# Attention row-max round trip through DRAM: issuing engine, split into store and load, and the semaphore containers

A Trainium2 kernel in raw Bass, reviewed for correctness before it was run.

## The reference

~~~python
import numpy as np
import jax
import jax.numpy as jnp
def _softmax(x, axis=-1):
    return jax.nn.softmax(x, axis=axis)
def _gelu(x):
    return jax.nn.gelu(x, approximate=True)
def _silu(x):
    return jax.nn.silu(x)
def _sigmoid(x):
    return jax.nn.sigmoid(x)
def _layernorm(x, axis=-1, eps=1e-05):
    m = jnp.mean(x, axis=axis, keepdims=True)
    v = jnp.var(x, axis=axis, keepdims=True)
    return (x - m) / jnp.sqrt(v + eps)
def _scatter_add(tgt, idx, src, axis=0):
    return tgt.at[idx].add(src)
def _segment_sum(src, seg, n):
    return jax.ops.segment_sum(src, seg, n)
kernel_name = 'mk_seq_preln_d2_jaxref_r8_0a0efd'
def setup_inputs(seed: int=0):
    np.random.seed(seed)
    _w = jnp.asarray
    def _L0_attn_setup():
        import jax, jax.numpy as jnp
        import numpy as np
        D_MODEL = 128
        NHEAD = 16
        HEAD_DIM = D_MODEL // NHEAD
        SCALE = float(np.sqrt(HEAD_DIM))
        key = jax.random.key(seed)
        ks = jax.random.split(key, 6)
        B, T = (2, 256)
        x = jax.random.normal(ks[0], (B, T, D_MODEL), dtype=jnp.float32)
        s = 1.0 / np.sqrt(D_MODEL)
        qkv_w = jax.random.uniform(ks[1], (3 * D_MODEL, D_MODEL), jnp.float32, -s, s)
        qkv_b = jax.random.uniform(ks[2], (3 * D_MODEL,), jnp.float32, -s, s)
        out_w = jax.random.uniform(ks[3], (D_MODEL, D_MODEL), jnp.float32, -s, s)
        out_b = jax.random.uniform(ks[4], (D_MODEL,), jnp.float32, -s, s)
        decay_alpha = jnp.full((NHEAD,), 0.1, dtype=jnp.float32)
        return {'x': x, 'qkv_w': qkv_w, 'qkv_b': qkv_b, 'out_w': out_w, 'out_b': out_b, 'decay_alpha': decay_alpha}
    _L0_attn_in = _L0_attn_setup()
    def _L0_ffn_setup():
        import jax, jax.numpy as jnp
        import numpy as np
        D_MODEL = 128
        key = jax.random.key(seed)
        k_x, k_w, k_a1, k_a2 = jax.random.split(key, 4)
        x = jax.random.normal(k_x, (4, 256, D_MODEL), dtype=jnp.float32)
        weight = jax.random.normal(k_w, (D_MODEL, D_MODEL), dtype=jnp.float32) * 0.02
        aux_weight1 = jax.random.normal(k_a1, (D_MODEL, D_MODEL), dtype=jnp.float32) * 0.02
        aux_weight2 = jax.random.normal(k_a2, (D_MODEL, D_MODEL), dtype=jnp.float32) * 0.02
        bias = jnp.zeros((D_MODEL,), dtype=jnp.float32)
        return {'x': x, 'weight': weight, 'aux_weight1': aux_weight1, 'aux_weight2': aux_weight2, 'bias': bias}
    _L0_ffn_in = _L0_ffn_setup()
    def _L1_attn_setup():
        import jax, jax.numpy as jnp
        import numpy as np
        import math
        B, S, D = (4, 256, 128)
        H = 16
        HD = D // H
        DL = 32
        LAMBDA_DECAY = 0.01
        key = jax.random.key(seed)
        ks = jax.random.split(key, 8)
        sc = lambda fan_in: 1.0 / math.sqrt(fan_in)
        return {'x': jax.random.normal(ks[0], (B, S, D), dtype=jnp.float32), 'W_q': jax.random.normal(ks[1], (D, D), dtype=jnp.float32) * sc(D), 'W_k': jax.random.normal(ks[2], (D, D), dtype=jnp.float32) * sc(D), 'W_v': jax.random.normal(ks[3], (D, D), dtype=jnp.float32) * sc(D), 'W_o': jax.random.normal(ks[4], (D, D), dtype=jnp.float32) * sc(D), 'W_down_kv': jax.random.normal(ks[5], (D, DL), dtype=jnp.float32) * sc(D), 'W_up_k': jax.random.normal(ks[6], (DL, D), dtype=jnp.float32) * sc(DL), 'W_up_v': jax.random.normal(ks[7], (DL, D), dtype=jnp.float32) * sc(DL)}
    _L1_attn_in = _L1_attn_setup()
    def _L1_ffn_setup():
        import jax, jax.numpy as jnp
        import numpy as np
        import math
        D_IN = 128
        FEATURES = (512, 512, 128)
        BATCH, SEQ = (8, 256)
        def _conn_dense(kernel_bool, x):
            w = jnp.where(kernel_bool, jnp.float32(1.0), jnp.float32(-1.0))
            return x @ w
        key = jax.random.key(seed)
        kx, kk0, kk1, kk2 = jax.random.split(key, 4)
        x = jax.random.normal(kx, (BATCH, SEQ, D_IN), dtype=jnp.float32)
        k0 = jax.random.randint(kk0, (2 * D_IN, FEATURES[0]), 0, 2).astype(jnp.bool_)
        k1 = jax.random.randint(kk1, (FEATURES[0], FEATURES[1]), 0, 2).astype(jnp.bool_)
        k2 = jax.random.randint(kk2, (FEATURES[1], FEATURES[2]), 0, 2).astype(jnp.bool_)
        s0 = jnp.asarray(1.0 / math.sqrt(2 * D_IN), dtype=jnp.float32)
        s1 = jnp.asarray(1.0 / math.sqrt(FEATURES[0]), dtype=jnp.float32)
        s2 = jnp.asarray(1.0 / math.sqrt(FEATURES[1]), dtype=jnp.float32)
        return {'x': x, 'k0': k0, 'k1': k1, 'k2': k2, 's0': s0, 's1': s1, 's2': s2}
    _L1_ffn_in = _L1_ffn_setup()
    _d = {'L0_attn_x': _L0_attn_in['x'], 'L0_attn_qkv_w': _L0_attn_in['qkv_w'], 'L0_attn_qkv_b': _L0_attn_in['qkv_b'], 'L0_attn_out_w': _L0_attn_in['out_w'], 'L0_attn_out_b': _L0_attn_in['out_b'], 'L0_attn_decay_alpha': _L0_attn_in['decay_alpha'], 'L0_ffn_weight': _L0_ffn_in['weight'], 'L0_ffn_aux_weight1': _L0_ffn_in['aux_weight1'], 'L0_ffn_aux_weight2': _L0_ffn_in['aux_weight2'], 'L0_ffn_bias': _L0_ffn_in['bias'], 'L1_attn_W_q': _L1_attn_in['W_q'], 'L1_attn_W_k': _L1_attn_in['W_k'], 'L1_attn_W_v': _L1_attn_in['W_v'], 'L1_attn_W_o': _L1_attn_in['W_o'], 'L1_attn_W_down_kv': _L1_attn_in['W_down_kv'], 'L1_attn_W_up_k': _L1_attn_in['W_up_k'], 'L1_attn_W_up_v': _L1_attn_in['W_up_v'], 'L1_ffn_k0': _L1_ffn_in['k0'], 'L1_ffn_k1': _L1_ffn_in['k1'], 'L1_ffn_k2': _L1_ffn_in['k2'], 'L1_ffn_s0': _L1_ffn_in['s0'], 'L1_ffn_s1': _L1_ffn_in['s1'], 'L1_ffn_s2': _L1_ffn_in['s2']}
    _x0 = _d['L0_attn_x']
    _d['L0_attn_x'] = jax.random.normal(jax.random.fold_in(jax.random.key(seed), 1), (8, 256, 128), dtype=_x0.dtype)
    del _x0
    return _d
def reference(L0_attn_x, L0_attn_qkv_w, L0_attn_qkv_b, L0_attn_out_w, L0_attn_out_b, L0_attn_decay_alpha, L0_ffn_weight, L0_ffn_aux_weight1, L0_ffn_aux_weight2, L0_ffn_bias, L1_attn_W_q, L1_attn_W_k, L1_attn_W_v, L1_attn_W_o, L1_attn_W_down_kv, L1_attn_W_up_k, L1_attn_W_up_v, L1_ffn_k0, L1_ffn_k1, L1_ffn_k2, L1_ffn_s0, L1_ffn_s1, L1_ffn_s2):
    def _L0_attn_ref(x, qkv_w, qkv_b, out_w, out_b, decay_alpha):
        import jax, jax.numpy as jnp
        import numpy as np
        D_MODEL = 128
        NHEAD = 16
        HEAD_DIM = D_MODEL // NHEAD
        SCALE = float(np.sqrt(HEAD_DIM))
        B, T, D = x.shape
        qkv = x @ qkv_w.T + qkv_b
        qkv = qkv.reshape(B, T, 3, NHEAD, HEAD_DIM).transpose(2, 0, 3, 1, 4)
        q, k, v = (qkv[0], qkv[1], qkv[2])
        logits = jnp.einsum('bhqd,bhkd->bhqk', q, k) / SCALE
        pos = jnp.arange(T, dtype=jnp.float32)
        dist = jnp.abs(pos[None, :] - pos[:, None])
        alpha = jax.nn.softplus(decay_alpha)
        logits = logits - alpha[:, None, None] * dist[None]
        attn = jax.nn.softmax(logits, axis=-1)
        out = jnp.einsum('bhqk,bhkd->bhqd', attn, v)
        out = out.transpose(0, 2, 1, 3).reshape(B, T, D)
        out = out @ out_w.T + out_b
        return out
    def _L0_ffn_ref(x, weight, aux_weight1, aux_weight2, bias):
        import jax, jax.numpy as jnp
        import numpy as np
        D_MODEL = 128
        h = jnp.einsum('btc,cd->btd', x, weight)
        h = jnp.einsum('btc,cd->btd', h, aux_weight1)
        h = jnp.einsum('btc,cd->btd', h, aux_weight2)
        return jnp.tanh(h + bias)
    def _L1_attn_ref(x, W_q, W_k, W_v, W_o, W_down_kv, W_up_k, W_up_v):
        import jax, jax.numpy as jnp
        import numpy as np
        import math
        B, S, D = (4, 256, 128)
        H = 16
        HD = D // H
        DL = 32
        LAMBDA_DECAY = 0.01
        b, s, d = x.shape
        q = x @ W_q
        k = x @ W_k
        v = x @ W_v
        latent_kv = (k + v) @ W_down_kv
        k_rec = (latent_kv @ W_up_k).reshape(b, s, H, HD).transpose(0, 2, 1, 3)
        v_rec = (latent_kv @ W_up_v).reshape(b, s, H, HD).transpose(0, 2, 1, 3)
        qh = q.reshape(b, s, H, HD).transpose(0, 2, 1, 3)
        scores = jnp.einsum('bhqd,bhkd->bhqk', qh, k_rec) / math.sqrt(d)
        t = jnp.arange(s, dtype=jnp.float32)
        decay = jnp.exp(-LAMBDA_DECAY * jnp.abs(t[:, None] - t[None, :]))
        scores = scores * decay[None, None, :, :]
        attn = jax.nn.softmax(scores, axis=-1)
        out = jnp.einsum('bhqk,bhkd->bhqd', attn, v_rec)
        out = out.transpose(0, 2, 1, 3).reshape(b, s, d)
        return out @ W_o
    def _L1_ffn_ref(x, k0, k1, k2, s0, s1, s2):
        import jax, jax.numpy as jnp
        import numpy as np
        import math
        D_IN = 128
        FEATURES = (512, 512, 128)
        BATCH, SEQ = (8, 256)
        def _conn_dense(kernel_bool, x):
            w = jnp.where(kernel_bool, jnp.float32(1.0), jnp.float32(-1.0))
            return x @ w
        h = jnp.concatenate([x, -x], axis=-1)
        h = s0 * _conn_dense(k0, h)
        h = jax.nn.relu(h) * 2
        h = s1 * _conn_dense(k1, h)
        h = jax.nn.relu(h) * 2
        h = s2 * _conn_dense(k2, h)
        return h
    x = L0_attn_x
    x = x + _L0_attn_ref(_layernorm(x, axis=-1), L0_attn_qkv_w, L0_attn_qkv_b, L0_attn_out_w, L0_attn_out_b, L0_attn_decay_alpha)
    x = x + _L0_ffn_ref(_layernorm(x, axis=-1), L0_ffn_weight, L0_ffn_aux_weight1, L0_ffn_aux_weight2, L0_ffn_bias)
    x = x + _L1_attn_ref(_layernorm(x, axis=-1), L1_attn_W_q, L1_attn_W_k, L1_attn_W_v, L1_attn_W_o, L1_attn_W_down_kv, L1_attn_W_up_k, L1_attn_W_up_v)
    x = x + _L1_ffn_ref(_layernorm(x, axis=-1), L1_ffn_k0, L1_ffn_k1, L1_ffn_k2, L1_ffn_s0, L1_ffn_s1, L1_ffn_s2)
    return x
_drawn_inputs = setup_inputs
def setup_inputs(seed=0):
    import zlib
    import numpy as np
    out = dict(_drawn_inputs(seed))
    spreads = {'L0_attn_decay_alpha': (0.10000000149011612, 0.6), 'L0_ffn_bias': (0.0, 0.1)}
    factors = {'L0_ffn_weight': 4.954, 'L0_ffn_aux_weight1': 4.862, 'L0_ffn_aux_weight2': 4.932}
    for name, (base, spread) in spreads.items():
        noise = np.random.default_rng([zlib.crc32(name.encode()), seed]).standard_normal(out[name].shape)
        drawn = base * np.exp(spread * noise) if base else spread * noise
        out[name] = jnp.asarray(drawn.astype(out[name].dtype))
    for name, factor in factors.items():
        out[name] = (out[name] * factor).astype(out[name].dtype)
    return out
~~~

## The kernel before

This version passed the check below.

Parts that the change does not touch are left out, as marked.

~~~python
from contextlib import ExitStack
import concourse.bass as bass
from concourse import mybir
F32 = mybir.dt.float32
F16 = mybir.dt.float16
I32 = mybir.dt.int32
U32 = mybir.dt.uint32
U8 = mybir.dt.uint8
ACT = mybir.ActivationFunctionType
ALU = mybir.AluOpType
AX = mybir.AxisListType
P = 128
B, T, D = 8, 256, 128
H, HD = 16, 8
QT = T // P
HALF = H // 2
FEAT = 512
NC4 = B * T // 512
EPS = 1e-5
LAMBDA = 0.01
SPLIT_ROWS = 4 * HD
ROW_MAX = 96
ROW_POS = 97
K_SCORE, K_DIAG, K_OFF = 96, 97, 101
NP_RING = 8
NEG_BIG = -3.0e38
ORDER = [HALF * r + 2 * j + e for r in range(2) for e in range(2) for j in range(4)]
def build(nc, a):
    ctx = ExitStack()
    with ctx:
        program(nc, ctx, a)
def program(nc, ctx, a):
    def sb(name, shape, dt=F32):
        return ctx.enter_context(nc.sbuf_tensor(name, shape, dt))
    def sem(name):
        return ctx.enter_context(nc.semaphore(name))
    def need(eng, semaphore, value):
        if value > 0:
            eng.wait_ge(semaphore, value)
    x_sb = sb("x_sb", [P, B * QT, D])
    ident = sb("ident", [P, P])
    w0_raw = sb("w0_raw", [P, 4, D])
    ffn0_raw = sb("ffn0_raw", [P, 3, D])
    w1_raw = sb("w1_raw", [P, 4, D])
# ... lines 45 to 84 left out
    w_ff2 = sb("w_ff2", [P, 4, D], F16)
    stack = sb("stack", [P, 2, 4, H, T], F16)
    vpad = sb("vpad", [P, 2, QT, H, 32])
    probs = sb("probs", [P, NP_RING, QT, T])
    red_out = sb("red_out", [P, 4, T], F16)
    xf = sb("xf", [P, 4, T])
    parts = sb("parts", [P, 2, 4, T], F16)
    stats = sb("stats", [P, QT, 6])
    mv = sb("mv", [P, QT, 2])
    vpe = sb("vpe", [P, QT])
    rstd = sb("rstd", [P, QT])
    xn = sb("xn", [P, QT, D])
    xn_t = sb("xn_t", [P, T])
    mx = sb("mx", [P, 2 * H])
    negmax = sb("negmax", [2 * HALF, 2, P], F16)
    acc_sb = sb("acc_sb", [P, 2 * T])
    rden = sb("rden", [P, 4, 8])
    att = sb("att", [P, QT, D])
    att_t = sb("att_t", [P, T])
    fstats = sb("fstats", [P, 4, 6])
# ... lines 105 to 111 left out
    fth = sb("fth", [P, 512])
    fx16 = sb("fx16", [P, 2, 512], F16)
    fr = probs[:, 0:4, :, :].rearrange("p s t c -> p s (t c)")
    fh = stack[:, 0, 0:2, :, :].rearrange("p v h t -> p (v h t)").rearrange("p (l a k n) -> p l a k n", l=2, a=2, k=4)
    outb = sb("outb", [P, 2, 512])
    bank = [ctx.enter_context(nc.psum_tensor(f"bank{i}", [P, 512], F32)) for i in range(8)]
    ps_score = bank[0:2]
    ps_main = bank[2:4]
    ps_alt = bank[4]
    ps_acc = bank[5]
    ps_m0 = bank[6]
    ps_m1 = bank[7]
    def dram(name, shape, dt=F16):
        return nc.dram_tensor(name, shape, dt, kind="Internal").ap()
    dq = [dram(f"dq{p}", [2, H, 2, HD, T]) for p in range(2)]
    dk = [dram(f"dk{p}", [2, 2, H, HD, T]) for p in range(2)]
    dmax = [dram(f"dmax{p}", [2, HALF, T]) for p in range(2)]
    dpos = dram("dpos", [2, H, T])
    x_d = a["L0_attn_x"].rearrange("b (t p) d -> p (b t) d", p=P)
    out_d = a["out"].rearrange("b (t p) d -> p (b t) d", p=P)
    ld_x = sem("ld_x")
    ld_w0 = sem("ld_w0")
    ld_w1 = sem("ld_w1")
    ld_bool = sem("ld_bool")
    ld_small = sem("ld_small")
    ld_alpha = sem("ld_alpha")
    al_zero = sem("al_zero")
    id_ready = sem("id_ready")
    iota_ready = sem("iota_ready")
    zero_ready = sem("zero_ready")
    zero1_ready = sem("zero1_ready")
    pe_setup = sem("pe_setup")
    act_setup = sem("act_setup")
    dve_setup = sem("dve_setup")
    act_tab = sem("act_tab")
    pos_st = sem("pos_st")
    pos_ld = sem("pos_ld")
    tables0 = sem("tables0")
    tables1 = sem("tables1")
    wff_ready = sem("wff_ready")
    x_done = sem("x_done")
    out_st = [sem("out_st0"), sem("out_st1")]
    class Layer:
        pass
    layers = []
    for n in range(2):
        L = Layer()
        L.n = n
        L.nv = 2 if n == 0 else 4
        for s in ("mean", "rstd", "xn", "xnT", "xnTe", "v", "ve", "qk", "xf", "hi", "lo", "wr", "rd", "rd2", "score",
                  "max", "main", "fix", "prob", "pv", "acc", "accT", "rden", "att", "attT", "attTe", "y", "cT", "cTe", "cwr", "crd",
                  "bias", "max0"):
            L.__dict__[s] = sem(f"L{n}_{s}")
        L.reads = 3 * L.nv
        L.scale = HD ** -0.5 if n == 0 else D ** -0.5
        layers.append(L)
    MAX_RD = [16, 32]
    def att_tensor(pe, L, i, par, score, prob, post, prep):
        opar = 1 - par
        s1 = L.n == 1
        xw = L.proj
        for s in range(H if score or prob or prep else 3):
            h = ORDER[s]
            half = s // HALF
            if score:
                if s % HALF == 0:
                    need(pe, L.rd if half == 0 else L.rd2, (i + 1) * (16 * L.reads))
                need(pe, L.max, 16 * i + s - 1)
                for t in range(QT):
                    mm = pe.matmul(ps_score[s % 2][:, t * T:(t + 1) * T],
                                   stack[0:K_SCORE, par, 0, h, t * P:(t + 1) * P],
                                   stack[0:K_SCORE, par, 1, h, :], start=True, stop=True)
                mm.then_inc(L.score, 1)
            if prob:
                c = 16 * i - 16 + s
                if s % HALF == 0:
                    need(pe, L.crd, (2 * i - 1 + half) * MAX_RD[L.n])
                need(pe, L.prob, c - 1)
                main = ps_main[s % 2]
                q, k = (lambda v, r, lo, hi: stack[0:r, opar, v, h, lo:hi]), (lambda v, r, t: stack[0:r, opar, v, h, t * P:(t + 1) * P])
                if not s1:
                    for t in range(QT):
                        o = 1 - t
                        d0 = t * T + t * P
                        pe.matmul(main[:, d0:d0 + P], k(1, K_DIAG, t), q(0, K_DIAG, t * P, t * P + P),
                                  start=True, stop=False)
                        pe.matmul(main[:, d0:d0 + P], dist16[:, :], al_id[:, 0, h, :], start=False, stop=False)
                        pe.matmul(main[:, d0:d0 + P], dist16[:, :], al_id[:, 1, h, :], start=False, stop=True)
                        f0 = t * T + o * P
                        mm = pe.matmul(main[:, f0:f0 + P], k(1, K_OFF, t), q(0, K_OFF, o * P, o * P + P),
                                       start=True, stop=True)
                    mm.then_inc(L.main, 1)
                else:
                    pe.matmul(main[:, 0:T], k(1, K_DIAG, 0), q(0, K_DIAG, 0, T), start=True, stop=True)
                    pe.matmul(main[:, T:2 * T], k(3, K_DIAG, 1), q(2, K_DIAG, 0, T), start=True, stop=True)
                    need(pe, L.fix, c)
                    pe.matmul(ps_alt[:, 0:P], k(3, K_DIAG, 0), q(2, K_DIAG, 0, P), start=True, stop=True)
                    pe.matmul(ps_alt[:, P:2 * P], k(1, K_DIAG, 1), q(0, K_DIAG, P, T), start=True,
                              stop=True).then_inc(L.main, 1)
            if s % 4 == 1 and (s > 1 and prob or s == 1 and post):
                g = (s // 4 - 1) % 4
                vb = opar if s > 1 else par
                if s > 1:
                    need(pe, L.prob, 16 * i - 16 + 4 * g + 4)
                    if g == 0:
                        need(pe, L.acc, i - 1)
                        need(pe, L.ve, i)
                else:
                    need(pe, L.prob, 16 * i - 16)
                r, e = g // 2, g % 2
                for t in range(QT):
                    for j in range(4):
                        hh = HALF * r + 2 * j + e
                        mm = pe.matmul(ps_acc[32 * j:32 * j + 32, r * T:(r + 1) * T],
                                       vpad[:, vb, t, hh, :], probs[:, (4 * g + j) % NP_RING, t, :],
                                       start=(e == 0 and t == 0), stop=(e == 1 and t == 1))
                mm.then_inc(L.pv, 1)
            if s == 1 and prob:
                need(pe, L.max, 16 * i)
                need(pe, x_done, L.x0 + i - 2)
                need(pe, L.cTe, 2 * i - 1)
                pe.transpose(ps_m0[0:16, 0:P], mx[:, 16:32], ident[:, :]).then_inc(L.cT, 1)
            if s == 3 and score:
                need(pe, L.xf, i + 1)
                need(pe, L.xnTe, i + 1)
                for t in range(QT):
                    mm = pe.matmul(ps_m1[:, t * D:(t + 1) * D], xn_t[:, t * P:(t + 1) * P], xw[:, 2, :],
                                   start=True, stop=True)
                mm.then_inc(L.v, 1)
            if s == 4 and prep:
                need(pe, L.xn, i + 2)
                need(pe, L.cTe, 2 * i)
                need(pe, L.xnTe, i + 1)
                for t in range(QT):
                    mm = pe.transpose(ps_m0[:, t * P:(t + 1) * P], xn[:, t, :], ident[:, :])
                mm.then_inc(L.xnT, 1)
            if post and (s == 5 if (score or prob) else s == 2):
                need(pe, L.acc, i - 1)
                if score:
                    need(pe, L.ve, i + 1)
                else:
                    need(pe, L.att, i - 2)
                for blk in range(4):
                    mm = pe.transpose(ps_m1[:, blk * P:(blk + 1) * P], acc_sb[:, blk * P:(blk + 1) * P], ident[:, :])
                mm.then_inc(L.accT, 1)
            if s == 7 and prep:
                need(pe, L.xnTe, i + 2)
                if post:
                    need(pe, L.att, i - 1)
                else:
                    need(pe, L.ve, i + 1)
                for w in range(2):
                    mm = pe.matmul(ps_m1[:, w * T:(w + 1) * T], xw[:, w, :], xn_t[:, :], start=True, stop=True)
                mm.then_inc(L.qk, 1)
            if post and (s == 8 if (score or prob) else s == 2):
                need(pe, L.att, i - 1)
                if prep:
                    need(pe, L.xnTe, i + 2)
                elif prob:
                    need(pe, L.cTe, 2 * i)
                need(pe, x_done, L.x0 + i - 2)
                for t in range(QT):
                    mm = pe.transpose(ps_m0[:, t * P:(t + 1) * P], att[:, t, :], ident[:, :])
                mm.then_inc(L.attT, 1)
            if s == 9 and score:
                need(pe, L.max, 16 * i + 8)
                if post:
                    need(pe, L.attTe, i - 1)
                elif prep:
                    need(pe, L.xnTe, i + 2)
                pe.transpose(ps_m0[0:16, 0:P], mx[:, 0:16], ident[:, :]).then_inc(L.cT, 1)
            if post and (s == 11 if (score or prob) else s == 2):
                need(pe, L.attTe, i - 1)
                if score:
                    need(pe, L.cTe, 2 * i + 1)
                for t in range(QT):
                    mm = pe.matmul(ps_m0[:, t * D:(t + 1) * D], att_t[:, t * P:(t + 1) * P], L.wo,
                                   start=True, stop=True)
                mm.then_inc(L.y, 1)
    def att_vector(dve, L, i, par, score, prob, post, prep):
        s1 = L.n == 1
        for s in range(H if score or prob or prep else 3):
            h = ORDER[s]
            if prob and s1:
                c = 16 * i - 16 + s
                need(dve, L.main, c + 1)
                diag = ps_main[s % 2][:, :].rearrange("p (a c) -> p a c", a=4)[:, 0:4:3, :]
                dve.copy_predicated(diag, masks[:, :, :].bitcast(U32),
                                    ps_alt[:, 0:2 * P].rearrange("p (a c) -> p a c", a=2)).then_inc(L.fix, 1)
            if score:
                need(dve, L.score, 16 * i + s + 1)
                if s % HALF == 0:
                    need(dve, L.cT, 2 * i - 1 + s // HALF)
                for t in range(QT):
                    tab = adist[:, h, :] if not s1 else ratio[:, :]
                    dve.tensor_tensor_reduce(
                        red_out[:, (2 * s + t) % 4, :], ps_score[s % 2][:, t * T:(t + 1) * T],
                        tab[:, (1 - t) * P:(1 - t) * P + T], 1.0, NEG_BIG, ALU.mult if s1 else ALU.add, ALU.max,
                        mx[:, 2 * h + t:2 * h + t + 1]).then_inc(L.max if t == 1 else L.max0, 1)
            if prep:
                n = i + 1
                if s == 0:
                    for t in range(QT):
                        dve.bn_stats(stats[:, t, :], x_sb[:, n * QT + t, :]).then_inc(L.mean, 1)
                if s == 1:
                    need(dve, L.mean, 4 * (n + 1) - 2)
                    need(dve, L.xn, n)
                    for t in range(QT):
                        dve.bn_aggr(mv[:, t, :], stats[:, t, :]).then_inc(L.mean, 1)
                if s == 3:
                    need(dve, L.rstd, 2 * (n + 1))
                    need(dve, L.xnT, n)
                    for t in range(QT):
                        ts = dve.tensor_scalar(xn[:, t, :], x_sb[:, n * QT + t, :], mv[:, t, 0:1], rstd[:, t:t + 1],
                                               ALU.subtract, ALU.mult)
                    ts.then_inc(L.xn, 1)
                if s == 8 and s1:
                    need(dve, L.qk, n + 1)
                    need(dve, L.lo, n)
                    for v in range(2):
                        tt = dve.tensor_tensor(xf[:, 2 * v:2 * v + 2, :], ps_m1[:, :].rearrange("p (a c) -> p a c", a=2),
                                               rowscale[:, 2 * v:2 * v + 2, :], ALU.mult)
                    tt.then_inc(L.xf, 1)
                if s == 9:
                    need(dve, L.xf, n + 1)
                    need(dve, L.wr, n * L.writes)
                    dve.tensor_copy(parts[:, 0, 0:L.nv, :], xf[:, 0:L.nv, :]).then_inc(L.hi, 1)
            if post:
                ns = 3 if not (score or prob) else None
                if s == (6 if ns is None else 2):
                    need(dve, L.accT, i - 1)
                    den = ps_m1[:, :].rearrange("p (b j c) -> p b j c", b=4, c=16)
                    dve.reciprocal(rden[:, :, :], den[:, :, :, HD]).then_inc(L.rden, 1)
                    need(dve, L.rden, i - 1)
                    need(dve, L.attT, i - 2)
                    for t in range(QT):
                        num = ps_m1[:, :].rearrange("p (r t j c) -> p t r j c", r=2, t=2, c=16)[:, t, :, :, 0:HD]
                        rd = rden[:, t:4:2, :].unsqueeze(3).to_broadcast([P, 2, 8, HD])
                        tt = dve.tensor_tensor(att[:, t, :].rearrange("p (r j c) -> p r j c", r=2, c=HD), num, rd,
                                               ALU.mult)
                    tt.then_inc(L.att, 1)
                if s == (12 if ns is None else 2):
                    need(dve, L.y, i - 1)
                    if L.n == 0:
                        need(dve, L.bias, i - 1)
                    m = i - 2
                    xs = x_sb[:, bass.ds(m * QT, QT), :]
                    dve.tensor_tensor(xs, ps_m0[:, 0:T].rearrange("p (t d) -> p t d", t=QT), xs,
                                      ALU.add).then_inc(x_done, 1)
    def att_scalar(act, L, i, par, score, prob, post, prep):
        opar = 1 - par
        s1 = L.n == 1
        for s in range(H if score or prob or prep else 3):
            if prob:
                c = 16 * i - 16 + s
                need(act, L.fix if s1 else L.main, c + 1)
                if s % 4 == 0:
                    need(act, L.pv, 4 * i - 5 + s // 4)
                act.activation(probs[:, s % NP_RING, :, :],
                               ps_main[s % 2][:, :].rearrange("p (a c) -> p a c", a=2), ACT.Exp).then_inc(L.prob, 1)
            if s == 2:
                if post:
                    need(act, L.pv, 4 * i - 4)
                    need(act, L.accT, i - 2)
                    act.activation(acc_sb[:, :], ps_acc[:, :], ACT.Copy).then_inc(L.acc, 1)
                if prob:
                    need(act, L.cT, 2 * i)
                    need(act, L.cwr, 16 * (2 * i - 2))
                    act.activation(negmax[:, 1, :], ps_m0[0:16, 0:P], ACT.Copy, scale=-1.0).then_inc(L.cTe, 1)
            if s == 4 and score:
                need(act, L.v, i + 1)
                need(act, L.pv, 4 * i - 4)
                dst = vpad[:, par, :, :, :].rearrange("p t (g e) (f c) -> p (t g) e f c", e=2, f=2)
                for e in range(2):
                    cp = act.activation(dst[:, :, e, e, 0:HD],
                                        ps_m1[:, 0:T].rearrange("p (g e c) -> p g e c", e=2, c=HD)[:, :, e, :], ACT.Copy)
                cp.then_inc(L.ve, 1)
            if s == 5 and prep:
                need(act, L.xnT, i + 2)
                need(act, L.v, i + 1 if score else 0)
                act.activation(xn_t[:, :], ps_m0[:, 0:T], ACT.Copy).then_inc(L.xnTe, 1)
            if s == 8 and prep and not s1:
                need(act, L.qk, i + 2)
                need(act, L.lo, i + 1)
                act.activation(xf[:, 0, :], ps_m1[:, 0:T], ACT.Identity, bias=bq_s[:, 0:1], scale=L.scale)
                act.activation(xf[:, 1, :], ps_m1[:, T:2 * T], ACT.Identity, bias=bq_s[:, 1:2]).then_inc(L.xf, 1)
            if post and s == (9 if (score or prob) else 2):
                need(act, L.attT, i - 1)
                need(act, L.y, i - 2)
                act.activation(att_t[:, :], ps_m0[:, 0:T], ACT.Copy).then_inc(L.attTe, 1)
            if s == 10 and score:
                need(act, L.cT, 2 * i + 1)
                need(act, L.cwr, 16 * (2 * i - 1))
                act.activation(negmax[:, 0, :], ps_m0[0:16, 0:P], ACT.Copy, scale=-1.0).then_inc(L.cTe, 1)
    def att_gpsimd(pool, L, i, par, score, prob, post, prep):
        opar = 1 - par
        if prob:
            max_rows(pool, L, i - 1, opar, 1)
        if prep:
            n = i + 1
            need(pool, L.mean, 4 * (n + 1))
            need(pool, L.rstd, 2 * n)
            need(pool, L.xn, n)
            pool.tensor_tensor(vpe[:, :], mv[:, :, 1], eps_c[:, :], ALU.add).then_inc(L.rstd, 1)
            need(pool, L.rstd, 2 * n + 1)
            pool.tensor_tensor(rstd[:, :], vpe[:, :], mhalf[:, :], ALU.pow).then_inc(L.rstd, 1)
            need(pool, L.hi, n + 1)
            pool.tensor_tensor(parts[:, 1, 0:L.nv, :], xf[:, 0:L.nv, :], parts[:, 0, 0:L.nv, :],
                               ALU.subtract).then_inc(L.lo, 1)
            if L.n == 0:
                xs = x_sb[:, bass.ds(n * QT, QT), :]
                need(pool, L.xn, n + 1)
                pool.tensor_tensor(xs, xs, bias_bc[:, :].unsqueeze(1).to_broadcast([P, QT, D]),
                                   ALU.add).then_inc(L.bias, 1)
        if score:
            max_rows(pool, L, i, par, 0)
    def att_sync(sp, L, i, par, score, prob, post, prep):
        opar = 1 - par
        nq = L.nv // 2
        if prep:
            n = i + 1
            need(sp, L.lo, n + 1)
            need(sp, L.rd, (n - 1) * 16 * L.reads)
            need(sp, L.rd2, (n - 1) * 16 * L.reads)
            for v in range(nq):
                for p in range(2):
                    sp.dma_start(dq[opar][v, :, p, :, :], parts[:, p, 2 * v, :]).then_inc(L.wr, 16)
            for v in range(nq):
                sp.dma_start(dk[opar][v].rearrange("p h d t -> (h d) p t"), parts[:, :, 2 * v + 1, :]).then_inc(L.wr, 16)
            need(sp, L.wr, (n + 1) * L.writes)
            for half in range(2):
                need(sp, L.main, 16 * i - 16 + 8 * (half + 1))
                rd = L.rd if half == 0 else L.rd2
                hs = slice(HALF * half, HALF * (half + 1))
                for v in range(nq):
                    for rep in range(2):
                        sp.dma_start(stack[16 * rep:16 * rep + 16, opar, 2 * v, hs, :],
                                     dq[opar][v, hs].rearrange("h p d t -> (p d) h t")).then_inc(rd, 16)
                        for p in range(2):
                            r0 = 16 * p + 8 * rep
                            sp.dma_start(stack[r0:r0 + 8, opar, 2 * v + 1, hs, :],
                                         dk[opar][v, p, hs].rearrange("h d t -> d h t")).then_inc(rd, 16)
    def max_rows(sp, L, b, bpar, half):
        need(sp, L.cTe, 2 * b + half + 1)
        need(sp, L.crd, (2 * b + half - 3) * MAX_RD[L.n])
        sp.dma_start(dmax[bpar][half].rearrange("h (t q) -> (h t) q", t=QT), negmax[:, half, :]).then_inc(L.cwr, 16)
        need(sp, L.cwr, 16 * (2 * b + half + 1))
        for v in range(L.nv // 2):
            sp.dma_start(stack[ROW_MAX:ROW_MAX + 1, bpar, 2 * v, HALF * half:HALF * (half + 1), :],
                         dmax[bpar][half:half + 1]).then_inc(L.crd, 16)
    FLAGS = lambda i: dict(score=0 <= i < B, prob=1 <= i <= B, post=2 <= i <= B + 1, prep=i + 1 < B)
    def attention(eng, L, body):
        for i in range(-1, B + 2):
            body(eng, L, i, i % 2, **FLAGS(i))
    for L in layers:
        L.writes = 16 * (3 * L.nv // 2)
        L.x0 = 0 if L.n == 0 else B + NC4
    layers[0].proj = w0_t
    layers[0].wo = w0_t[:, 3, :]
    layers[1].wo = w1_raw[:, 3, :]
    proj1 = sb("proj1", [P, 3, D])
    layers[1].proj = proj1
    class Ffn:
        pass
    ffn = []
    for n in range(2):
        Fz = Ffn()
        Fz.n = n
        for s in ("mean", "rstd", "xn", "xnT", "xnTe", "y", "th", "hi", "lo", "h", "r", "rhi", "rlo"):
            Fz.__dict__[s] = sem(f"F{n}_{s}")
        ffn.append(Fz)
    def ffn_norm_vector(dve, F, c):
        for t in range(4):
            dve.bn_stats(fstats[:, t, :], x_sb[:, 4 * c + t, :]).then_inc(F.mean, 1)
        dve.wait_ge(F.mean, 8 * c + 4)
        need(dve, F.rstd, 2 * c)
        for t in range(4):
            dve.bn_aggr(fmv[:, t, :], fstats[:, t, :]).then_inc(F.mean, 1)
        need(dve, F.rstd, 2 * (c + 1))
        need(dve, F.xnT, c)
        for t in range(4):
            ts = dve.tensor_scalar(fxn[:, t, :], x_sb[:, 4 * c + t, :], fmv[:, t, 0:1], frstd[:, t:t + 1],
                                   ALU.subtract, ALU.mult)
        ts.then_inc(F.xn, 1)
    def ffn_norm_gpsimd(pool, F, c):
        pool.wait_ge(F.mean, 8 * (c + 1))
        need(pool, F.xn, c)
        pool.tensor_tensor(fvpe[:, :], fmv[:, :, 1], eps4[:, :], ALU.add).then_inc(F.rstd, 1)
        pool.wait_ge(F.rstd, 2 * c + 1)
        pool.tensor_tensor(frstd[:, :], fvpe[:, :], mhalf4[:, :], ALU.pow).then_inc(F.rstd, 1)
    def ffn_norm_tensor(pe, F, c, ps):
        pe.wait_ge(F.xn, c + 1)
        for t in range(4):
            mm = pe.transpose(ps[:, t * P:(t + 1) * P], fxn[:, t, :], ident[:, :])
        mm.then_inc(F.xnT, 1)
    block = ctx.enter_context(nc.Block())
    @block.sync
    def _(sp):
        sp.dma_start(w0_raw[:, 0:3, :], a["L0_attn_qkv_w"].rearrange("(n p) d -> p n d", p=P)).then_inc(ld_w0, 16)
        sp.dma_start(w0_raw[:, 3, :], a["L0_attn_out_w"]).then_inc(ld_w0, 16)
        for b in range(B):
            sp.dma_start(x_sb[:, QT * b:QT * (b + 1), :], x_d[:, QT * b:QT * (b + 1), :]).then_inc(ld_x, 16)
            if b == 1:
                sp.wait_ge(al_zero, 1)
                sp.dma_start(al[:, 0:H], a["L0_attn_decay_alpha"].partition_broadcast(P)).then_inc(ld_alpha, 16)
                sp.dma_start(al[0:H, H:H + 1], a["L0_attn_decay_alpha"].rearrange("(h o) -> h o", o=1)).then_inc(ld_alpha, 16)
                sp.dma_start(bias0_rows[:, :], a["L0_attn_qkv_b"].rearrange("(n p) -> n p", p=P)).then_inc(ld_small, 16)
                sp.dma_start(bo_row[:, :], a["L0_attn_out_b"].rearrange("(o n) -> o n", o=1)).then_inc(ld_small, 16)
                sp.dma_start(bf_row[:, :], a["L0_ffn_bias"].rearrange("(o n) -> o n", o=1)).then_inc(ld_small, 16)
                for n in range(3):
                    sp.dma_start(s_cols[:, n:n + 1], a[f"L1_ffn_s{n}"].partition_broadcast(P)).then_inc(ld_small, 16)
        for n, name in enumerate(("L0_ffn_weight", "L0_ffn_aux_weight1", "L0_ffn_aux_weight2")):
            sp.dma_start(ffn0_raw[:, n, :], a[name]).then_inc(ld_w1, 16)
# ... lines 525 to 538 left out
        sp.wait_ge(zero_ready, 1)
        for par in range(2):
            sp.dma_start(stack[ROW_POS:ROW_POS + 2, par, 0, :, :], dpos).then_inc(pos_ld, 16)
            sp.dma_start(stack[ROW_POS + 2:ROW_POS + 4, par, 1, :, :], dpos).then_inc(pos_ld, 16)
        attention(sp, layers[0], att_sync)
        attention(sp, layers[1], att_sync)
# ... lines 545 to 550 left out
    def _(pool):
# ... lines 552 to 570 left out
        for c in range(NC4):
            ffn_norm_gpsimd(pool, ffn[0], c)
        attention(pool, layers[1], att_gpsimd)
        F = ffn[1]
        for c in range(NC4):
            ffn_norm_gpsimd(pool, F, c)
            pool.wait_ge(F.hi, c + 1)
            pool.tensor_tensor(fx16[:, 1, :], fxn_t[:, :], fx16[:, 0, :], ALU.subtract).then_inc(F.lo, 1)
            for m in range(8):
                pool.wait_ge(F.rhi, 8 * c + m + 1)
                pool.tensor_tensor(fh[:, m // 4, 1, m % 4, :], fr[:, m % 4, :], fh[:, m // 4, 0, m % 4, :],
                                   ALU.subtract).then_inc(F.rlo, 1)
    @block.vector
    def _(dve):
        done = [0]
        def step(ins):
            done[0] += 1
            ins.then_inc(dve_setup, 1)
            dve.wait_ge(dve_setup, done[0])
        for par in range(2):
            for v in range(2):
                dve.memset(stack[:, par, v, :, :].rearrange("p h t -> p (h t)").bitcast(U32), 0)
        step(dve.memset(upos[:, 3, :], 0.0))
        for par in range(2):
            for v in range(2):
                st = dve.memset(stack[ROW_MAX:P, par, v, :, :], 1.0)
        st.then_inc(zero_ready, 1)
        dve.wait_ge(iota_ready, 3)
# ... lines 599 to 601 left out
        step(dve.tensor_scalar(al_tmp[:, 0, :], al[:, :], -1.0, None, ALU.mult))
        step(dve.tensor_tensor(al_tmp[:, 1, :], al[:, :], al_tmp[:, 0, :], ALU.max))
        dve.wait_ge(act_tab, 2)
        step(dve.scalar_tensor_tensor(out=al_tmp[:, 0, :], in0=al[:, :], scalar=0.0, in1=al_tmp[:, 3, :],
                                      op0=ALU.max, op1=ALU.add))
        step(dve.tensor_scalar(al_tmp[:, 1, :], al_tmp[:, 0, :], -1.0, None, ALU.mult))
        dve.tensor_scalar(toe_abs[:, :], toe[:, :], -1.0, None, ALU.mult)
        step(dve.tensor_scalar(upos[:, 0, :], cen[0:H, :], -1.0, None, ALU.mult))
        dve.tensor_tensor(toe_abs[:, :], toe[:, :], toe_abs[:, :], ALU.max)
        step(dve.tensor_tensor(upos[:, 1, :], cen[0:H, :], upos[:, 0, :], ALU.max))
        for h in range(H):
            dve.tensor_scalar(adist[:, h, :], toe_abs[:, :], al_tmp[:, 1, h:h + 1], None, ALU.mult)
# ... lines 614 to 641 left out
        F = ffn[0]
        dve.wait_ge(x_done, B)
        for c in range(NC4):
            ffn_norm_vector(dve, F, c)
            dve.wait_ge(F.th, c + 1)
            xs = x_sb[:, 4 * c:4 * c + 4, :]
            dve.tensor_tensor(xs, xs, fth[:, :].rearrange("p (t d) -> p t d", t=4), ALU.add).then_inc(x_done, 1)
        dve.tensor_scalar(toe_abs[:, :], toe[:, :], 0.0, None, ALU.min).then_inc(tables1, 1)
        dve.wait_ge(tables1, 1)
        for par in range(2):
            for v in range(2, 4):
                dve.memset(stack[:, par, v, :, :].rearrange("p h t -> p (h t)").bitcast(U32), 0)
        dve.tensor_copy(proj1[:, 0, :], w1_raw[:, 0, :])
        dve.tensor_copy(proj1[:, 1:3, :], w_eff[:, 0:2, :]).then_inc(tables1, 1)
        dve.wait_ge(tables1, 2)
        for par in range(2):
            dve.memset(stack[ROW_MAX:P, par, 2:4, :, :], 1.0)
        dve.wait_ge(act_tab, 5)
        for v in (0, 2):
# ... lines 661 to 673 left out
        F = ffn[1]
        dve.wait_ge(x_done, 2 * B + NC4)
        for c in range(NC4):
            ffn_norm_vector(dve, F, c)
            dve.wait_ge(F.xnTe, c + 1)
            need(dve, F.h, 8 * c - 4)
            dve.tensor_copy(fx16[:, 0, :], fxn_t[:, :]).then_inc(F.hi, 1)
            for m in range(8):
                dve.wait_ge(F.r, 8 * c + m + 1)
                if m % 4 == 0 and c:
                    dve.wait_ge(F.h, 8 * c) if m == 0 else dve.wait_ge(F.y, c)
                dve.tensor_copy(fh[:, m // 4, 0, m % 4, :], fr[:, m % 4, :]).then_inc(F.rhi, 1)
            dve.wait_ge(F.y, c + 1)
            if c >= 2:
# ... lines 688 to 692 left out
    def _(act):
        act.wait_ge(dve_setup, 4)
        act.activation(al_tmp[:, 2, :], al_tmp[:, 1, :], ACT.Exp, scale=-1.0).then_inc(act_tab, 1)
        act.wait_ge(act_tab, 1)
        act.activation(al_tmp[:, 3, :], al_tmp[:, 2, :], ACT.Ln, bias=1.0).then_inc(act_tab, 1)
        act.wait_ge(pe_setup, 1)
        act.activation(w0_t[:, :, :].rearrange("p n d -> p (n d)"), ps_m0[:, :], ACT.Copy).then_inc(act_setup, 1)
# ... lines 700 to 708 left out
        F = ffn[0]
        for c in range(NC4):
            act.wait_ge(F.xnT, c + 1)
            act.activation(fxn_t[:, :], bank[0][:, :], ACT.Copy).then_inc(F.xnTe, 1)
            act.wait_ge(F.y, c + 1)
            need(act, x_done, B + c)
            act.activation(fth[:, :], bank[1][:, :], ACT.Tanh).then_inc(F.th, 1)
        act.wait_ge(tables1, 1)
        act.activation(ratio[:, :], toe_abs[:, :], ACT.Exp, scale=2 * LAMBDA).then_inc(act_tab, 1)
# ... lines 718 to 722 left out
        F = ffn[1]
        act.wait_ge(ld_small, 96)
        for c in range(NC4):
            act.wait_ge(F.xnT, c + 1)
            need(act, F.lo, c)
            act.activation(fxn_t[:, :], bank[0][:, :], ACT.Copy).then_inc(F.xnTe, 1)
            for m in range(8):
                act.wait_ge(F.h, 8 * c + m + 1)
                need(act, F.rlo, 8 * c + m - 3)
                act.activation(fr[:, m % 4, :], bank[1 + m % 4][:, :], ACT.Relu,
                               scale=s2_cols[:, m // 4:m // 4 + 1]).then_inc(F.r, 1)
    @block.tensor
    def _(pe):
# ... lines 736 to 760 left out
        F = ffn[0]
        for c in range(NC4):
            need(pe, F.xnTe, c)
            ffn_norm_tensor(pe, F, c, bank[0])
            pe.wait_ge(F.xnTe, c + 1)
            need(pe, F.th, c)
            for t in range(4):
# ... lines 768 to 772 left out
        F = ffn[1]
        pe.wait_ge(wff_ready, 4)
        for c in range(NC4):
            need(pe, F.xnTe, c)
            ffn_norm_tensor(pe, F, c, bank[0])
            for m in range(8):
                if m == 0:
                    pe.wait_ge(F.lo, c + 1)
                if m == 4:
                    pe.wait_ge(F.rlo, 8 * c + 4)
                need(pe, F.r, 8 * c + m - 3)
                ps = bank[1 + m % 4]
# ... lines 785 to 792 left out
                mm.then_inc(F.h, 1)
            pe.wait_ge(F.rlo, 8 * (c + 1))
            need(pe, x_done, 2 * B + NC4 + c)
            for t in range(4):
# ... lines 797 to 801 left out
_INS = ['L0_attn_x', 'L0_attn_qkv_w', 'L0_attn_qkv_b', 'L0_attn_out_w', 'L0_attn_out_b', 'L0_attn_decay_alpha',
# ... lines 803 to 805 left out
def kernel(**inputs):
# ... lines 807 to 812 left out
    for name in _INS:
# ... lines 814 to 817 left out
        aps[name] = nc.dram_tensor(f"in_{name}_dram", v.shape, _mybir.dt.from_np(v.dtype), kind="ExternalInput").ap()
    aps["out"] = nc.dram_tensor("out_0_dram", (8, 256, 128), _mybir.dt.float32, kind="ExternalOutput").ap()
# ... lines 820 to 823 left out
~~~

## The change

The negated row maxima of each attention half go from `negmax` to the DRAM buffer `dmax` and back into row 96 of `stack`. This version issues those transfers from the Scalar queue, where `negmax` is produced, and no longer from GpSimd. `max_rows` becomes `max_store` and `max_load`, placed three steps apart so that the store's latency hides behind exponentials, and GpSimd is left with the norm, low-part and bias work. The `Layer` and `Ffn` classes become `SimpleNamespace` objects holding the same semaphores.

~~~diff
--- before.py
+++ after.py
@@ -1,5 +1,6 @@
 from contextlib import ExitStack
+from types import SimpleNamespace
 import concourse.bass as bass
 from concourse import mybir
 F32 = mybir.dt.float32
 F16 = mybir.dt.float16
@@ -150,19 +151,14 @@
     tables1 = sem("tables1")
     wff_ready = sem("wff_ready")
     x_done = sem("x_done")
     out_st = [sem("out_st0"), sem("out_st1")]
-    class Layer:
-        pass
     layers = []
     for n in range(2):
-        L = Layer()
-        L.n = n
+        L = SimpleNamespace(n=n, **{s: sem(f"L{n}_{s}") for s in ("mean", "rstd", "xn", "xnT", "xnTe", "v", "ve", "qk", "xf", "hi", "lo", "wr", "rd", "rd2", "score",
+                  "max", "main", "fix", "prob", "pv", "acc", "accT", "rden", "att", "attT", "attTe", "y", "cT", "cTe", "cwr", "crd",
+                  "bias", "max0")})
         L.nv = 2 if n == 0 else 4
-        for s in ("mean", "rstd", "xn", "xnT", "xnTe", "v", "ve", "qk", "xf", "hi", "lo", "wr", "rd", "rd2", "score",
-                  "max", "main", "fix", "prob", "pv", "acc", "accT", "rden", "att", "attT", "attTe", "y", "cT", "cTe", "cwr", "crd",
-                  "bias", "max0"):
-            L.__dict__[s] = sem(f"L{n}_{s}")
         L.reads = 3 * L.nv
         L.scale = HD ** -0.5 if n == 0 else D ** -0.5
         layers.append(L)
     MAX_RD = [16, 32]
@@ -377,8 +373,16 @@
                 if prob:
                     need(act, L.cT, 2 * i)
                     need(act, L.cwr, 16 * (2 * i - 2))
                     act.activation(negmax[:, 1, :], ps_m0[0:16, 0:P], ACT.Copy, scale=-1.0).then_inc(L.cTe, 1)
+            if prob and s == 3:
+                max_store(act, L, i - 1, opar, 1)
+            if prob and s == 6:
+                max_load(act, L, i - 1, opar, 1)
+            if score and s == 11:
+                max_store(act, L, i, par, 0)
+            if score and s == 14:
+                max_load(act, L, i, par, 0)
             if s == 4 and score:
                 need(act, L.v, i + 1)
                 need(act, L.pv, 4 * i - 4)
                 dst = vpad[:, par, :, :, :].rearrange("p t (g e) (f c) -> p (t g) e f c", e=2, f=2)
@@ -403,11 +407,8 @@
                 need(act, L.cT, 2 * i + 1)
                 need(act, L.cwr, 16 * (2 * i - 1))
                 act.activation(negmax[:, 0, :], ps_m0[0:16, 0:P], ACT.Copy, scale=-1.0).then_inc(L.cTe, 1)
     def att_gpsimd(pool, L, i, par, score, prob, post, prep):
-        opar = 1 - par
-        if prob:
-            max_rows(pool, L, i - 1, opar, 1)
         if prep:
             n = i + 1
             need(pool, L.mean, 4 * (n + 1))
             need(pool, L.rstd, 2 * n)
@@ -422,10 +423,8 @@
                 xs = x_sb[:, bass.ds(n * QT, QT), :]
                 need(pool, L.xn, n + 1)
                 pool.tensor_tensor(xs, xs, bias_bc[:, :].unsqueeze(1).to_broadcast([P, QT, D]),
                                    ALU.add).then_inc(L.bias, 1)
-        if score:
-            max_rows(pool, L, i, par, 0)
     def att_sync(sp, L, i, par, score, prob, post, prep):
         opar = 1 - par
         nq = L.nv // 2
         if prep:
@@ -450,16 +449,17 @@
                         for p in range(2):
                             r0 = 16 * p + 8 * rep
                             sp.dma_start(stack[r0:r0 + 8, opar, 2 * v + 1, hs, :],
                                          dk[opar][v, p, hs].rearrange("h d t -> d h t")).then_inc(rd, 16)
-    def max_rows(sp, L, b, bpar, half):
-        need(sp, L.cTe, 2 * b + half + 1)
-        need(sp, L.crd, (2 * b + half - 3) * MAX_RD[L.n])
-        sp.dma_start(dmax[bpar][half].rearrange("h (t q) -> (h t) q", t=QT), negmax[:, half, :]).then_inc(L.cwr, 16)
-        need(sp, L.cwr, 16 * (2 * b + half + 1))
+    def max_store(eng, L, b, bpar, half):
+        need(eng, L.cTe, 2 * b + half + 1)
+        need(eng, L.crd, (2 * b + half - 3) * MAX_RD[L.n])
+        eng.dma_start(dmax[bpar][half].rearrange("h (t q) -> (h t) q", t=QT), negmax[:, half, :]).then_inc(L.cwr, 16)
+    def max_load(eng, L, b, bpar, half):
+        need(eng, L.cwr, 16 * (2 * b + half + 1))
         for v in range(L.nv // 2):
-            sp.dma_start(stack[ROW_MAX:ROW_MAX + 1, bpar, 2 * v, HALF * half:HALF * (half + 1), :],
-                         dmax[bpar][half:half + 1]).then_inc(L.crd, 16)
+            eng.dma_start(stack[ROW_MAX:ROW_MAX + 1, bpar, 2 * v, HALF * half:HALF * (half + 1), :],
+                          dmax[bpar][half:half + 1]).then_inc(L.crd, 16)
     FLAGS = lambda i: dict(score=0 <= i < B, prob=1 <= i <= B, post=2 <= i <= B + 1, prep=i + 1 < B)
     def attention(eng, L, body):
         for i in range(-1, B + 2):
             body(eng, L, i, i % 2, **FLAGS(i))
@@ -470,17 +470,12 @@
     layers[0].wo = w0_t[:, 3, :]
     layers[1].wo = w1_raw[:, 3, :]
     proj1 = sb("proj1", [P, 3, D])
     layers[1].proj = proj1
-    class Ffn:
-        pass
     ffn = []
     for n in range(2):
-        Fz = Ffn()
-        Fz.n = n
-        for s in ("mean", "rstd", "xn", "xnT", "xnTe", "y", "th", "hi", "lo", "h", "r", "rhi", "rlo"):
-            Fz.__dict__[s] = sem(f"F{n}_{s}")
-        ffn.append(Fz)
+        ffn.append(SimpleNamespace(**{s: sem(f"F{n}_{s}") for s in (
+            "mean", "rstd", "xn", "xnT", "xnTe", "y", "th", "hi", "lo", "h", "r", "rhi", "rlo")}))
     def ffn_norm_vector(dve, F, c):
         for t in range(4):
             dve.bn_stats(fstats[:, t, :], x_sb[:, 4 * c + t, :]).then_inc(F.mean, 1)
         dve.wait_ge(F.mean, 8 * c + 4)
~~~

## The check

The check is the build for the chip, then a run in the instruction-level simulator with its race detector on. The run must end, and the outputs must be finite and agree with the reference within bounds. The ways it can end:

A. it passes
B. a data race: two accesses to the same memory (SBUF, PSUM or DRAM) that nothing orders, a PSUM bank conflict among them
C. a semaphore race: a wait that different increments can meet, or an increment or clear that is not ordered with a wait and can change what the wait sees
D. deadlock or hang: instructions wait on each other for ever, whether the build finds the cycle, the simulator stops, or the run times out
E. NaN or inf turns up in an output or on the way
F. wrong values: finite, but they differ from the reference by more than the check allows
G. a read of memory that was never written or still holds another tile's data, or an access out of bounds
H. the build refuses the kernel: no space, an operand or instruction that the hardware rules do not allow, or a check of the builder such as low-precision accumulation
I. the chip stops the program with an error

## The review, before the run

**Deadlock on the Scalar queue (riskiest).** ACT now blocks on DMA completions in the middle of its stream.
- PE at s=8 needs `L.crd` at `2*i*MAX_RD`, which is the half-1 load of block i-1. ACT issues that load at s=6, after `L.main` or `L.fix` for step 6.
- PE reaches step 6 with `prob` through step 4, `acc` from ACT s=2 and `ve` from ACT s=4. All of these precede the load.
- PE at s=0 of trip i needs `(2i-1)*MAX_RD`, the half-0 load issued at s=14 of trip i-1. For i=1 this is trip 0, where ACT has no `prob` waits.
- The `cwr` wait in `max_load` depends only on a store ACT issued three steps earlier.
- At i=8 only the half-1 pair is issued, which brings `crd` to `16*MAX_RD`, the last value PE waits for. At i=-1 and i=9 none is issued. No cycle found.

**Counts.** Number the transfers k = 2b+half.
- The store waits `cTe` at k+1. ACT produces this at s=2 (value 2i) before the s=3 store, and at s=10 (value 2i+1) before the s=11 store.
- The load waits `cwr` at 16(k+1), so no two stores are in flight together.
- Each load adds 16 in layer 0 and 2×16 in layer 1, matching `MAX_RD = [16, 32]`.
- The Trainium skill's DMA page warns about transfers in flight sharing one semaphore. Here PE waits for the full sum of a pair. Load k+1 is issued only after ACT has seen a `main` or `fix` that PE reached by passing the wait for load k. No other increment can meet a wait.

**`negmax`.** ACT writes it and the DMA reads it after `need(eng, L.cTe, ...)`. The rewrites are guarded by `cwr` at 16(2i-2) and 16(2i-1), values ACT has already waited for in an earlier `max_load`. Across layers the last load waits 256, so layer 1 starts clean.

**`dmax`.** Store k reuses the buffer of k-4. The `crd` wait of `(2b+half-3)*MAX_RD` is exactly the completion of load k-4. Across layers, ACT's last `main` waits cover PE's `crd` waits.

**`stack` row 96.** The DMA writes it and PE reads it through `K_DIAG` and `K_OFF`.
- Readers of block b-2 finished a trip earlier, and ACT waited for each of their steps.
- `K_SCORE = 96` leaves row 96 out of the score reads. Position rows start at 97 and SP writes rows 0–31.
- The initial fill of 1.0 precedes the `L.max` increments that lead to `cT` and then to ACT.

**Ordering lost on GpSimd (least trusted place).** GpSimd no longer waits on `cTe`, `cwr` or `crd`, and the half-0 load no longer follows its preparation work.
- `parts[:, 1]` is protected by `L.hi`, which DVE increments only after `L.wr`.
- `xf` reuse waits `L.lo` on ACT in layer 0 and on DVE in layer 1.
- `mv`, `vpe` and `rstd` are closed by `mean`, `rstd` and `xn`. Across layers, DVE consumes the old `rstd` before it produces the new `mean`.
- The bias add waits `xn` at n+1, and the residual add waits `L.bias` at i-1.
- In the last FFN, GpSimd writes `fh` (aliasing `stack`) only after `F.rhi`, which follows all of layer 1 on DVE.
- PE's former indirect knowledge of DVE and ACT progress remains through `L.max` at 16i-1 and ACT's program order.

**Queue legality and shapes.** The transfers are f16 to f16 with no cast, accumulate or transpose. The skill's DMA page lists ACT as a hardware descriptor queue for plain copies. The patterns are unchanged: 16×128 out, 1×8×256 back.

**Python.** `opar` already exists in `att_scalar`. `max_store` and `max_load` are bound before the block bodies run. `n=n` keeps `L.n`. `F.n` is gone and no shown FFN code reads it; omitted lines are a small residual risk.

**Numerics.** No arithmetic, table or layout changes.

Chances: A 92%, B 2.5%, C 1.5%, D 1.5%, E 0.3%, F 0.7%, G 0.5%, H 0.8%, I 0.2%.

Forecast: A

## The result

The version passed the check.

## Which parts matter

Each of these was run through the same check:

- the change without its part at lines 154 to 164 (from `class Layer:`) of the kernel before: passed the check

## Why

The change has three parts. The row-max transfers move from GpSimd to the Scalar queue. `max_rows` is split into `max_store` and `max_load`. The semaphore containers become `SimpleNamespace` objects.

The run without the `Layer` part also passed, so that part is not needed for the pass. That run still contained the queue move, so it too passed with the new issue points. The wait analysis below is read from the code.

**Where the transfers sit in ACT's program.** This is the tightest place, because ACT now issues the loads that PE waits for, while ACT itself waits for PE.
- In att_scalar each step's exponential comes first, under `need(act, L.fix if s1 else L.main, c + 1)`. The new calls follow it.
- The half-1 load is at s=6. In PE's order, main of steps 0 to 7 comes before the s=8 wait `need(pe, L.crd, (2 * i - 1 + half) * MAX_RD[L.n])`. ACT therefore reaches its load before PE needs it.
- A load placed at s=8 would hang. ACT would wait at its s=8 exponential for the main of s=8, and PE would wait before that main for the load standing after the exponential. Step 7 is the last legal place (not run).
- The half-0 load at s=14 has the same limit. Step 15 would still be legal, but step 0 of the next trip would not (not run).
- The store has a lower bound. The half-0 store waits for `cTe` 2i+1, which ACT itself increments at s=10, and the call is at s=11. At s=9 ACT would wait for its own later increment (not run).

**Counts.** With k = 2b+half, store k waits `cTe` k+1 and load k waits `cwr` 16(k+1).
- ACT waits for each store before it can issue the next, so one store at most is in flight on `cwr`.
- For `crd`, load 2i-1 is issued after main of s=6. PE reached that main by passing its s=0 wait for 2i-1 loads. For i of 1 to 7, load 2i is issued after main of s=14, past PE's s=8 wait for 2i loads; load 0 has no load of its layer before it. Two load steps never overlap.
- In layer 1 one step has two loads in flight, and the waits use the sum 32 from `MAX_RD = [16, 32]`. A wait for 16 there could be met before both loads had landed.

**Buffers used again.**
- `dmax[bpar][half]` returns after four transfers, and `(2 * b + half - 3) * MAX_RD[L.n]` is the completion of load k-4.
- `negmax` is rewritten under `cwr` values that an earlier `max_load` has already waited for.
- Row 96 of `stack` at parity i was last read for block i-2 in trip i-1. ACT has waited for every main or fix of that trip before the next load into that row. In layer 1, PE's main increment at a step follows that step's `ps_alt` matmuls; ACT's wait on `fix` covers it, because DVE increments `fix` only after waiting for `L.main`.

**What GpSimd lost.** It no longer waits on `cTe`, `cwr` or `crd`, so it may run ahead. Its remaining work has its own waits: `L.hi` for `parts`, `L.mean` and `L.xn` for the norm buffers, and `need(pool, L.xn, n + 1)` before the bias add. If one of these had relied on the old transfer waits, the move could have exposed a race.

**Containers.** `L.n` is kept by `n=n`. `Fz.n` is dropped, and the passing build shows that no executed line reads it.

The evidence does not settle whether the three-step gap hides the DMA latency. No timing is shown.

## On a chip

The Trainium skill's DMA page lists plain copies issued from ACT among the DMAs whose descriptors the hardware generates, and it treats data as landed only at the full semaphore count, which these waits require. Nothing shown measures how long ACT's exponentials stall behind the wait in `max_load` on a chip.

## The review in hindsight

The forecast was right. The step that decided it placed PE and ACT in one order: "PE reaches step 6 with `prob` through step 4, `acc` from ACT s=2 and `ve` from ACT s=4. All of these precede the load." That showed ACT reaching its load before PE's wait at s=8.

The second useful step was "Load k+1 is issued only after ACT has seen a `main` or `fix` that PE reached by passing the wait for load k." It closed the question of two loads sharing `crd`.

The review ended the deadlock part with "No cycle found" without stating the margin. The code shows it: one step later than 7 for half 1, or later than 15 for half 0, would close a cycle. The place named least trusted, GpSimd's lost waits, was checked buffer by buffer and needed nothing from the old transfer waits.

## What to carry to other kernels

When a DMA and its waits move to another engine's queue, check that each issue point lies in that engine's program order between two bounds: after any increment of that same engine that it waits for, and before the first instruction of that engine that depends on a consumer waiting for the DMA. Then look at the engine the waits left, and check that each buffer it still touches has a wait of its own. For a semaphore shared by several DMAs, wait for the full sum of those in flight together, and check that no later DMA on that semaphore can be issued before its issuer has seen, by its own wait or through an engine that passed such a wait, that they have landed, since a partial count does not tell which bytes have landed.
